# A change to a kernel

A Trainium2 kernel in raw Bass. Each change is traced through the code before it is run; then its result is given, and at the end why.

## The inputs

From the reference program:

~~~python
kernel_name = 'mk_vit_tower_postln_d1_tok_img256_r4_0890c2'
~~~

The reference program's inputs, by name, type and shape:

~~~text
x: float32 [128, 64, 64, 64]
L0_tok_ln_q_w: float32 [64]
L0_tok_ln_q_b: float32 [64]
L0_tok_Wq: float32 [64, 64]
L0_tok_ln_kv_w: float32 [64]
L0_tok_ln_kv_b: float32 [64]
L0_tok_Wkv: float32 [128, 64]
L0_tok_proj_w: float32 [64, 64]
L0_tok_proj_b: float32 [64]
L0_attn_w_qkv: float32 [64, 192]
L0_attn_w_proj: float32 [64, 64]
L0_attn_b_proj: float32 [64]
L0_attn_slopes: float32 [8]
L0_ffn_router_w: float32 [8, 64]
L0_ffn_w1: float32 [8, 64, 64]
L0_ffn_b1: float32 [8, 64]
L0_ffn_w2: float32 [8, 64, 64]
L0_ffn_b2: float32 [8, 64]
~~~

## The kernel

This version passes the check below. Parts that the changes do not touch are left out, as marked.

~~~python
from contextlib import ExitStack
import concourse.bass as bass
from concourse import mybir
ALU = mybir.AluOpType
ACT = mybir.ActivationFunctionType
AX = mybir.AxisListType.X
F32 = mybir.dt.float32
F16 = mybir.dt.float16
I32 = mybir.dt.int32
def vit_tower_kernel(nc, x, ln_q_w, ln_q_b, Wq, ln_kv_w, ln_kv_b, Wkv, proj_w, proj_b,
                     w_qkv, w_proj, b_proj, slopes, router_w, w1, b1, w2, b2, out):
    P = 128
    B, C, HH, WW = x.shape
    ST = 4
    N = ST * ST
    PX = HH * WW // 2
    HEADS = slopes.shape[0]
# ... lines 18 to 23 stand in the diff
    EPS = 1e-5
    WS = 64.0
# ... lines 26 to 28 left out
    assert (C, D, N, P) == (64, 8, 16, 128) and B % 2 == 0
    def done(i, r, lag, per, plus=0):
        if isinstance(i, int):
            return max(0, max(0, min(UNITS, 4 * i + r - lag + 1)) * per + plus)
# ... lines 33 to 41 left out
    def chain(eng, sem, base):
        n = [0]
        def link(ins):
            n[0] += 1
            ins.then_inc(sem, 1)
            eng.wait_ge(sem, base + n[0])
# ... lines 48 to 59 left out
    with ExitStack() as ctx:
        def sb(name, shape, dt=F32):
            return ctx.enter_context(nc.sbuf_tensor(name, shape, dt))
        def sem(name):
            return ctx.enter_context(nc.semaphore(name))
        ps = ctx.enter_context(nc.psum_tensor("ps", [P, 8, 512], F32))
        psf = ps[:].rearrange("p b c -> p (b c)")
        KB = ps[:, 0, :]
        CB = ps[:, 1, :]
        VB = [ps[:, 2, :], ps[:, 3, :]]
        QB = [ps[:, g, :] for g in range(4)]
        SB = ps[:, 4, :]
        B5 = ps[:, 5, :]
        B6 = ps[:, 6, :]
        B7 = ps[:, 7, :]
        B67 = ps[:, 6:8, :]
        TG = 4 * ST * 2
        sgr = SB.rearrange("p (n w) -> p n w", w=TG)
        ident = sb("ident", [P, P])
        blockmask = sb("blockmask", [P, P])
        headmask = sb("headmask", [P, SL])
        hm4 = sb("hm4", [P, 4])
        w_ckv = sb("w_ckv", [P, 3 * P])
        selk = sb("selk", [P, TG])
        selv = sb("selv", [P, TG])
        selbk = sb("selbk", [P, SL])
# ... lines 86 to 101 stand in the diff
        b1p = sb("b1p", [P, E // 2])
        b2v = sb("b2v", [P, P])
        ld2 = sem("ld2")
        with ExitStack() as early:
            def sb1(name, shape, dt=F32):
                return early.enter_context(nc.sbuf_tensor(name, shape, dt))
# ... lines 108 to 118 left out
            pos = sb1("pos", [P, 3])
            slb = sb1("slb", [P, 8])
            nsl = sb1("nsl", [P, 8])
            bprow64 = sb1("bprow64", [P, 64])
# ... lines 123 to 125 left out
            l2 = sb1("l2", [P, P])
            vs = sb1("vs", [P, 2, N * P])
            kqs = sb1("kqs", [P, ST, PX // ST])
# ... lines 129 to 131 left out
            ssq = sb1("ssq", [P, 4])
# ... lines 133 to 135 left out
            yrs = sb1("yrs", [P, N, 3])
            eps_c = sb1("eps_c", [P, 1])
            mxb = sb1("mxb", [P, SL])
            sb2 = sb1("sb2", [P, SL])
# ... lines 140 to 146 left out
            red = sb1("red", [P, P])
            qps = sb1("qps", [P, P])
            hT = sb1("hT", [P, 2, P])
# ... lines 150 to 154 left out
            VW = 4 * D + D
            vpad = sb1("vpad", [P, 2, SL * VW])
            vpl = sb1("vpl", [P, P])
            kpl = sb1("kpl", [P, P])
# ... lines 159 to 168 stand in the diff
            s_set = sem("s_set")
            s_dve0 = sem("s_dve0")
            s_act0 = sem("s_act0")
            s_pe0 = sem("s_pe0")
# ... lines 173 to 210 left out
            vk_ev = sem("vk_ev")
# ... lines 212 to 219 left out
            o_done = sem("o_done")
            oT_done = sem("oT_done")
# ... lines 222 to 229 stand in the diff
            NV = 2
            NM = 2
            def heads(ap):
                return ap.rearrange("p (m c) -> p m c", c=C)
            def row(ap, n):
                return ap.unsqueeze(0).to_broadcast([P, n])
            @block.sync
            def _(sp):
                sp.wait_ge(s_zero, 9)
                todo = [
# ... lines 240 to 245 left out
                    (bprow64[:], row(b_proj, 64)), (slb[:], row(slopes, 8)),
                ]
                for m in range(2):
                    r = slice(64 * m, 64 * m + 64)
                    todo += [
                        (pb_col[r, :], proj_b.unsqueeze(1)),
                        (w_aq[r, 64 * m:64 * m + 64], w_qkv[:, 0:64]),
# ... lines 253 to 262 stand in the diff
                    for b in range(ST):
                        sp.dma_start(xb[:, r, b * PX // ST:(b + 1) * PX // ST].rearrange("p (a w) -> p a w", w=WW),
                                     xr[r // 2, r % 2, b, bass.ds(i, 1)].rearrange("o p a w -> (o p) a w")).then_inc(
# ... lines 266 to 268 left out
                late_todo = []
                for m in range(2):
                    h = slice(64 * m, 64 * m + 64)
# ... lines 272 to 278 stand in the diff
                assert len(late_todo) == LOADS2
                for dst, src in late_todo:
                    sp.dma_start(dst, src, allow_slow_non_contiguous=True).then_inc(ld2, 16)
                with sp.Fori(1, UNITS // 4) as i:
                    for r in range(4):
                        load(i, r)
            @block.tensor
            def _(pe):
# ... lines 287 to 295 stand in the diff
                    W = 4 * D
                    def selected():
                        if there(i, r, 1):
# ... lines 299 to 301 left out
                            for b in range(ST):
                                nc.tensor.matmul(B7[b * TG:(b + 1) * TG, :], selk[:], kqs[:, b, :], start=True,
                                                 stop=False)
                            for b in range(ST):
                                mm = nc.tensor.matmul(B7[b * TG:(b + 1) * TG, :], selv[:], sqs[:, b, :],
                                                      start=False, stop=True)
                            mm.then_inc(sel_pe, 1)
# ... lines 309 to 324 left out
                    def keys(j):
# ... lines 326 to 328 left out
                        for m in range(2):
                            own = slice(m * C, (m + 1) * C)
# ... lines 331 to 333 left out
                        for m in range(2):
                            own = slice(m * C, (m + 1) * C)
                            mm = nc.tensor.matmul(CB[(1 - m) * C:(2 - m) * C, :],
                                                  w_ckv[own, m * C:(m + 1) * C], xv[own, j],
                                                  start=True, stop=True)
                        mm.then_inc(kc_pe, 1)
# ... lines 340 to 344 left out
                    def values(v):
# ... lines 346 to 348 left out
                        for d in (2 * v, 2 * v + 1):
                            for b in range(ST):
                                n = (d % 2) * ST + b
                                for m, h in ((0, 0), (1, 1), (0, 1), (1, 0)):
                                    own = slice(m * C, (m + 1) * C)
                                    mm = nc.tensor.matmul(VB[m][h * C:(h + 1) * C, n * C:(n + 1) * C],
# ... lines 355 to 357 left out
                        mm.then_inc(v_pe, 1)
                    def queries():
                        if there(i, r, -1):
                            pe.wait_ge(xs_done, done(i, r, -1, 1))
                            pe.wait_ge(vk_ev, done(i, r, 3, 2))
                            if s == 1:
                                pe.wait_ge(st_ev, pairs(i, r, 0, 2))
                            for m in range(2):
                                own = slice(m * C, (m + 1) * C)
                                mm = nc.tensor.matmul(B67[:, m, 0:P], red[own, :], w_qc[own, :], start=True, stop=True)
                            mm.then_inc(qp_pe, 1)
                    def queries_turned():
                        if there(i, r, -1):
                            pe.wait_ge(q2_done, done(i, r, -1, 1))
                            pe.wait_ge(qp_ev, done(i, r, -1, 1))
                            nc.tensor.transpose(B7[:, 0:P], q2[:], ident[:]).then_inc(tq_pe, 1)
                    def attn_qk():
                        if there(i, r, 3):
                            pe.wait_ge(hT_done, done(i, r, 3, 1))
                            nc.tensor.matmul(B6[:, 0:P], w_aq[:], hT[:, o, :], start=True, stop=True)
                            nc.tensor.matmul(B6[:, P:2 * P], w_ak[:], hT[:, o, :], start=True,
                                             stop=True).then_inc(qk_pe, 1)
                    def attn_vk():
                        if there(i, r, 3):
                            pe.wait_ge(qk_ev, done(i, r, 3, 2))
# ... lines 383 to 389 stand in the diff
                        if there(i, r, 4):
# ... lines 391 to 400 left out
                    def attend():
                        if not there(i, r, 4):
                            return
                        pe.wait_ge(lt_done, done(i, r, 5, 1))
                        pe.wait_ge(vk_ev, done(i, r, 4, 2))
                        pe.wait_ge(mask_done, done(i, r, 4, NM))
                        for jj in range(4):
                            for g in range(4):
                                at = g * 4 * VW + jj * W
                                mm = nc.tensor.matmul(B5[g * W:(g + 1) * W, 0:P], vpad[:, s, at:at + W],
                                                      sm[:, (4 * g + jj) * P:(4 * g + jj + 1) * P], start=(jj == 0),
                                                      stop=(jj == 3 and s == 0))
                        if s == 1:
                            pe.wait_ge(sb_done, pairs(i, r, -1))
                            pe.wait_ge(qd_done, pairs(i, r, -1))
                            mm = nc.tensor.matmul(B5[:, 0:P], sblk[:], qdm[:], start=False, stop=True)
                        mm.then_inc(o_done, 1)
                    def aggregated():
                        if there(i, r, 2):
                            pe.wait_ge(agg_done, done(i, r, 2, 1))
                            pe.wait_ge(qp_ev, done(i, r, -1, 1))
                            pe.wait_ge(vk_ev, done(i, r, 3, 2))
                            nc.tensor.transpose(B6[:, 0:P], aggn[:], ident[:]).then_inc(agT_pe, 1)
# ... lines 424 to 427 left out
                                             stop=True).then_inc(pj_done, 1)
# ... lines 429 to 440 stand in the diff
                    scores()
# ... lines 442 to 464 left out
            def _(act):
                nc.scalar.preload_act_table_set('natural_log_exp_and_others')
                act.wait_ge(s_dve0, 1)
# ... lines 468 to 470 left out
                nc.scalar.activation(qd_tok[:], scr[:, 2, :], ACT.Exp, scale=pos[:, 0:1]).then_inc(s_act0, 1)
                act.wait_ge(s_dve0, 2)
                def step(i, r):
                    s = r % 2
                    o = 1 - s
                    def squares(src, dst, to=None):
                        return nc.scalar.activation(src if to is None else to, src, ACT.Square, accum_out=dst)
# ... lines 478 to 482 left out
                    def values(v):
                        if there(i, r, 0):
                            act.wait_ge(v_pe, done(i, r, 1, NV, v + 1))
                            act.wait_ge(pv_ch, done(i, r, 2, ST, 2 * v + 2 - ST))
                            nc.scalar.activation(
                                vs[:, s, v * 8 * P:(v + 1) * 8 * P].rearrange("p (n m c) -> p m n c", m=2, c=C),
                                ps[:, 2:4, :].rearrange("p m (n c) -> p m n c", c=C), ACT.Copy).then_inc(vs_done, 1)
                    def gather(j):
                        if there(i, r, -1):
# ... lines 492 to 495 left out
                            nc.scalar.activation(
                                xd[:, j, :].rearrange("p (b t) -> p b t", b=ST),
                                xb[:, f, :].rearrange("p (b t d) -> p d b t", b=ST, d=ST)[:, j],
                                ACT.Copy).then_inc(xd_done, 1)
                    if there(i, r, 1):
                        act.wait_ge(sel_pe, done(i, r, 1, 1))
                        act.wait_ge(tr_pe, done(i, r, 2, 1))
                        nc.scalar.activation(ssb[:], B7, ACT.Copy).then_inc(sev_done, 1)
                    if there(i, r, 3):
# ... lines 505 to 510 left out
                        nc.scalar.activation(qT[:, o, :], B6[:, 0:P], ACT.Copy, scale=ATT_SCALE).then_inc(qk_ev, 1)
                        nc.scalar.activation(kT[:, o, :], B6[:, P:2 * P], ACT.Copy).then_inc(qk_ev, 1)
# ... lines 513 to 519 stand in the diff
                        act.wait_ge(lt_done, done(i, r, 5, 1))
                        nc.scalar.activation(
                            vpad[:, o, :].rearrange("p (m h w) -> p m h w", m=2, w=VW)[:, :, :, 0:D],
                            B67[:, :, 0:C].rearrange("p m (h d) -> p m h d", d=D), ACT.Copy).then_inc(vk_ev, 1)
                        if s == 1:
                            act.wait_ge(s_pe, pairs(i, r, -1))
# ... lines 526 to 532 stand in the diff
                        act.wait_ge(pr_done, done(i, r, 5, 1))
                        nc.scalar.activation(oT[:], B5[:, 0:P], ACT.Copy).then_inc(oT_done, 1)
                    values(0)
                    if there(i, r, -1):
                        act.wait_ge(qp_pe, done(i, r, -1, 1))
                        act.wait_ge(tq_pe, done(i, r, 0, 1))
                        nc.scalar.activation(heads(qps[:]), B67[:, :, 0:C], ACT.Copy)
# ... lines 540 to 546 stand in the diff
                    act.wait_ge(den_done, done(i, r, 2, 1))
                    act.wait_ge(newt_ch, (4 * i + r + 2) * 3)
                    act.wait_ge(qp_ev, done(i, r, -1, 1))
                    act.wait_ge(ln_sq, done(i, r, 5, 1))
                    link(nc.scalar.activation(sgr[:, 0:4, 18:19], ssq[:].unsqueeze(2), ACT.Copy))
# ... lines 552 to 577 left out
            def _(pool):
# ... lines 579 to 595 left out
                def step(i, r):
                    s = r % 2
                    o = 1 - s
                    if there(i, r, 2):
# ... lines 600 to 610 left out
                        for j in range(2):
                            pool.wait_ge(pv_ch, done(i, r, 2, ST, j - 1))
                            nc.gpsimd.tensor_tensor(pv[:, j * 4 * P:(j + 1) * 4 * P], pv[:, j * 4 * P:(j + 1) * 4 * P],
                                                    pv[:, (j + 2) * 4 * P:(j + 3) * 4 * P],
                                                    ALU.add).then_inc(pv_done, 1)
                    if there(i, r, 3):
                        pool.wait_ge(qk_ev, done(i, r, 3, 2))
                        pool.wait_ge(sc_done, done(i, r, 5, 4))
                        nc.gpsimd.tensor_tensor(
                            qm[:, o, :].rearrange("p (j c) -> p j c", c=P),
                            qT[:, o, :].unsqueeze(1).to_broadcast([P, 4, P]),
                            hm4[:].unsqueeze(2).to_broadcast([P, 4, P]), ALU.mult).then_inc(qm_done, 1)
                        pool.wait_ge(vk_ev, done(i, r, 3, 2))
                        nc.gpsimd.tensor_tensor(htok[:, o, :], htok[:, o, :], bp_row[:],
                                                ALU.add).then_inc(hb_done, 1)
                    if there(i, r, -2):
                        f = (r + 2) % 4
                        H = PX // 4
# ... lines 629 to 631 left out
                        for h in range(2):
                            ins = nc.gpsimd.tensor_tensor(xt[:, h * H:(h + 1) * H], xb[:, f, h * H:(h + 1) * H],
# ... lines 634 to 640 left out
                        nc.gpsimd.tensor_tensor(red[:], xp[:, 0, :], xp[:, 1, :], ALU.add).then_inc(xs_done, 1)
                units(pool, step)
            @block.vector
            def _(dve):
                dve.wait_ge(s_pool0, 7)
                dve.wait_ge(ld_w, 16 * LOADS)
# ... lines 647 to 656 left out
                link(V.tensor_reduce(hm4[:], headmask[:].rearrange("p (g j) -> p j g", j=4), AX, ALU.add))
# ... lines 658 to 660 left out
                link(V.tensor_copy(pos[:, 0:1], posi[:]))
                link(V.tensor_scalar(pos[:, 1:2], pos[:, 0:1], -1.0, float(P), ALU.mult, ALU.add))
                link(V.tensor_scalar(nsl[:], slb[:], -1.0, None, ALU.mult))
# ... lines 664 to 670 stand in the diff
                for j, g_at in ((0, 0), (1, 2), (2, 2)):
                    link(V.tensor_tensor(rows[:, j, :], rows[:, j, :], lnb[:, g_at, :], ALU.mult))
                    link(V.tensor_reduce(col[:, 2:3], rows[:, j, :], AX, ALU.add))
                    link(V.tensor_scalar(col[:, 3:4], col[:, 2:3], -1.0 / C, None, ALU.mult))
                    link(V.tensor_scalar(rows[:, j, :], rows[:, j, :], col[:, 3:4], None, ALU.add))
# ... lines 676 to 680 left out
                link(V.scalar_tensor_tensor(w_ckv[:, 0:P], blockmask[:], -1.0 / C, ident[:], ALU.mult, ALU.add))
                for m in range(2):
                    h = slice(m * C, (m + 1) * C)
# ... lines 684 to 694 stand in the diff
                    link(V.tensor_scalar(w_qc[h, 0:C], ps[h, 0, m * C:(m + 1) * C], 1.0 / N, None, ALU.mult))
                for j, dst in ((1, w_ckv[:, 2 * P:3 * P]), (2, w_ckv[:, P:2 * P]), (3, w_pj[:])):
# ... lines 697 to 705 stand in the diff
                    def keys(j):
                        if there(i, r, 0):
# ... lines 708 to 711 left out
                            V.tensor_tensor(kqs[:, j, :].rearrange("p (t d) -> p t d", d=ST),
# ... lines 713 to 715 left out
                    def mask(f):
                        if there(i, r, 4):
# ... lines 718 to 720 left out
                            V.tensor_tensor(sm[:, f * 1024:(f + 1) * 1024].rearrange("p (h c) -> p h c", c=P),
                                            ps[:, 2 * f:2 * f + 2, :].rearrange("p g (h c) -> p (g h) c", c=P),
                                            decay[:], ALU.mult).then_inc(mask_done, 1)
                    if there(i, r, 3):
                        dve.wait_ge(pj_done, done(i, r, 3, 1))
# ... lines 726 to 732 stand in the diff
                        dve.wait_ge(h1_done, done(i, r, 6, 1))
                        dve.wait_ge(hb_done, done(i, r, 5, 1))
# ... lines 735 to 745 stand in the diff
                    mask(1)
                    keys(0)
                    if there(i, r, 2):
                        dve.wait_ge(pv_done, done(i, r, 2, 2))
                        V.tensor_reduce(agg[:], pv[:, 0:8 * P].rearrange("p (n c) -> p c n", c=P), AX,
                                        ALU.add).then_inc(agg_ch, 1)
                        dve.wait_ge(agg_ch, done(i, r, 2, 1))
                        dve.wait_ge(agT_pe, done(i, r, 3, 1))
                        V.tensor_tensor(aggn[:].rearrange("p (j d) -> p j d", d=D),
                                        agg[:].rearrange("p (j d) -> p j d", d=D),
                                        rden[:].unsqueeze(2).to_broadcast([P, SL, D]), ALU.mult).then_inc(agg_done, 1)
# ... lines 757 to 764 left out
                    if there(i, r, -1):
                        dve.wait_ge(tq_pe, done(i, r, 0, 1))
                        for m in range(2):
                            ins = V.tensor_scalar(q2[:, m * C:(m + 1) * C], qps[:, m * C:(m + 1) * C],
                                                  yrs[:, 2 + m, 2:3], None, ALU.mult)
                        ins.then_inc(q2_done, 1)
# ... lines 771 to 775 left out
                    if there(i, r, 1):
# ... lines 777 to 779 left out
                        link(V.tensor_tensor(mxb[:], sbias, mx[:], ALU.add))
                        link(V.tensor_tensor(sb2[:], sbias, mxb[:], ALU.subtract))
                        V.tensor_tensor(sn, sn, sb2[:].unsqueeze(1).to_broadcast([P, N, SL]),
                                        ALU.add).then_inc(s3_done, 1)
# ... lines 784 to 791 stand in the diff
                        dve.wait_ge(s_pe, pairs(i, r, -1))
                        V.tensor_tensor(kd[:].rearrange("p (m h d) -> p m h d", m=2, d=D),
                                        kpl[:].rearrange("p (m h d) -> p m h d", m=2, d=D),
                                        kdec[:].unsqueeze(1).unsqueeze(3).to_broadcast([P, 2, HEADS, D]),
# ... lines 796 to 800 left out
                    if there(i, r, 1):
# ... lines 802 to 805 left out
                        V.tensor_reduce(den[:], sn.rearrange("p n j -> p j n"), AX, ALU.add).then_inc(den_done, 1)
# ... lines 807 to 811 left out
        NP = E // 2
        T = 8
        with ExitStack() as late:
            def sb2(name, shape, dt=F32):
                return late.enter_context(nc.sbuf_tensor(name, shape, dt))
            b2h = sb2("b2h", [P, P], F16)
            b2l = sb2("b2l", [P, P], F16)
            selj = sb2("selj", [P, E])
# ... lines 820 to 826 stand in the diff
            comb = sb2("comb", [P, T, E])
            cmb = sb2("cmb", [P, 2, 4, 64], F16)
            top = sb2("top", [P, 8, T])
            rank = sb2("rank", [P, E])
            st = sb2("st", [P, 2, 4 * P])
            tokT = sb2("tokT", [P, 4, 4 * P])
            cbT = sb2("cbT", [P, 2, 4 * P], F16)
            hid = sb2("hid", [P, 4, 2, 4 * P])
            yT = sb2("yT", [P, 4 * P])
            y = sb2("y", [P, 2, 4 * P])
            y2 = sb2("y2", [P, 4 * P])
            nst = sb2("nst", [P, 4, 8])
            yrs2 = sb2("yrs2", [P, 2, 8])
            outb = sb2("outb", [P, 2, 4 * P])
            z2 = sem("z2")
            w_ch = sem("w_ch")
            w_set = sem("w_set")
# ... lines 844 to 851 stand in the diff
            comb_done = sem("comb_done")
            tr_c = sem("tr_c")
# ... lines 854 to 867 left out
            UB = [ps[:, 0:2, :], ps[:, 2:4, :]]
            BB = [ps[:, 4, :], ps[:, 5, :]]
            YB = ps[:, 6, :]
            TB = ps[:, 7, :]
# ... lines 872 to 874 left out
            def gdone(i, r, lag, per, plus=0):
                if isinstance(i, int):
                    return max(0, max(0, min(G, 4 * i + r - lag + 1)) * per + plus)
                return i * (4 * per) + (r - lag + 1) * per + plus
            def gthere(i, r, lag):
                return not isinstance(i, int) or 0 <= 4 * i + r - lag < G
# ... lines 881 to 895 left out
            def _(pool):
                nc.gpsimd.memset(cmb[:], 0.0).then_inc(z2, 1)
# ... lines 898 to 910 stand in the diff
                        pool.wait_ge(out_done[s], 64 * (2 * i + (r - 2) // 2))
                        nc.gpsimd.tensor_tensor(
                            outb[:, s, :].rearrange("p (t c) -> p t c", c=C),
                            y[:, s, :].rearrange("p (t c) -> p t c", c=C),
# ... lines 915 to 921 stand in the diff
                        nc.gpsimd.tensor_tensor(y2[:], y[:, o, :], y[:, o, :], ALU.mult).then_inc(sq_done, 1)
                groups(pool, step)
            @block2.sync
            def _(sp):
                def store(i, s):
                    sp.wait_ge(y_done, i * 2 + (s + 1))
# ... lines 928 to 933 left out
                with sp.Fori(0, G // 2) as i:
                    store(i, 0)
                    store(i, 1)
                for s in range(2):
                    sp.wait_ge(out_done[s], G // 2 * 64)
            @block2.tensor
            def _(pe):
                pe.wait_ge(ld2, 16 * LOADS2)
# ... lines 942 to 967 stand in the diff
                        mm.then_inc(tr_c, 1)
                def up(i, r, p, ahead=0):
                    if gthere(i, r, -ahead):
                        pe.wait_ge(gelu_done, gdone(i, r, -ahead, NP, p - NP - 1))
                        if p == 0:
                            pe.wait_ge(ev_t, gdone(i, r, -ahead, 1))
                        for m in range(2):
                            h = slice(64 * m, 64 * m + 64)
                            mm = nc.tensor.matmul(UB[p % 2][:, m, :], w1p[h, p, :], tokT[h, (r + ahead) % 4, :],
                                                  start=True, stop=True)
                        mm.then_inc(up_done, 1)
# ... lines 979 to 994 left out
                def down(i, r, p, back=0):
                    if gthere(i, r, back):
                        pe.wait_ge(hc_done, gdone(i, r, back, 2 * NP, 2 * p + 2 - 2 * NP))
                        for m in range(2):
                            h = slice(64 * m, 64 * m + 64)
                            mm = nc.tensor.matmul(YB[h, :], w2p[:, p, :], hid[:, p, m, :], start=False,
                                                  stop=(p == NP - 1), skip_group_check=True)
                        mm.then_inc(dn_done, 1)
                def turn_back(i, r):
                    if gthere(i, r, 1):
                        pe.wait_ge(ev_c, gdone(i, r, -1, 1))
                        pe.wait_ge(ev_yt, gdone(i, r, 1, 1))
                        for k in range(4):
                            mm = nc.tensor.transpose(TB[:, k * P:(k + 1) * P], yT[:, k * P:(k + 1) * P], ident[:])
                        mm.then_inc(tr_y, 1)
                def step(i, r):
                    up(i, r, 1)
                    turn_tokens(i, r)
# ... lines 1013 to 1019 stand in the diff
                    up(i, r, 3)
# ... lines 1021 to 1029 left out
            def _(act):
                act.wait_ge(ld2, 16 * LOADS2)
                def tokens(i, r):
# ... lines 1033 to 1044 stand in the diff
                        act.wait_ge(comb_done, gdone(i, r, -1, 1))
                        nc.scalar.activation(top[:, 5, :], top[:, 4, :], ACT.Tanh, scale=0.5).then_inc(th_done, 1)
                def weights(i, r):
                    if gthere(i, r, -1):
                        act.wait_ge(tr_c, gdone(i, r, -1, 1))
                        nc.scalar.activation(cbT[0:64, 1 - r % 2, :], TB[0:64, :], ACT.Copy).then_inc(ev_c, 1)
                def gelu(i, r, p, ahead=0):
                    if gthere(i, r, -ahead):
                        act.wait_ge(up_done, gdone(i, r, -ahead, NP, p + 1 - NP))
                        act.wait_ge(dn_done, gdone(i, r, 1 - ahead, NP, p + 1 - NP))
                        nc.scalar.activation(hid[:, p, :, :], UB[p % 2], ACT.Gelu,
                                             bias=b1p[:, p:p + 1]).then_inc(gelu_done, 1)
                def summed(i, r):
                    if gthere(i, r, 1):
                        act.wait_ge(dn_done, gdone(i, r, 1, NP))
                        act.wait_ge(tr_y, gdone(i, r, 2, 1))
                        nc.scalar.activation(yT[:], YB, ACT.Copy, scale=0.5).then_inc(ev_yt, 1)
                def turned(i, r):
                    if gthere(i, r, 1):
                        act.wait_ge(tr_y, gdone(i, r, 1, 1))
                        act.wait_ge(y_done, gdone(i, r, 3, 1))
                        nc.scalar.activation(y[:, 1 - r % 2, :], TB, ACT.Copy).then_inc(ev_y, 1)
                def step(i, r):
                    gelu(i, r, 1)
# ... lines 1069 to 1075 stand in the diff
                    gelu(i, r, 0, 1)
                    halves(i, r)
                groups(act, step)
            @block2.vector
            def _(dve):
                V = nc.vector
                dve.wait_ge(z2, 1 + E)
                dve.wait_ge(ld2, 16 * LOADS2)
# ... lines 1084 to 1092 left out
                link(V.tensor_tensor(selj[:], selj[:], ident[:, 32 + E:32 + 2 * E], ALU.add))
                link(V.tensor_copy(ident16[:], ident[:]))
                V.tensor_copy(sel[:], selj[:].unsqueeze(2).to_broadcast([P, E, C])).then_inc(w_set, 1)
                def over_e(ap):
                    return ap.unsqueeze(2).to_broadcast([P, T, E])
                rank_b = rank[:].unsqueeze(1).to_broadcast([P, T, E])
                first, at1, second, at2, gap, half, share1, share2 = [top[:, j, :] for j in range(8)]
                def choose(i, r):
# ... lines 1101 to 1108 stand in the diff
                    link(V.tensor_tensor(ra[:], ra[:], rank_b, ALU.mult))
                    link(V.tensor_reduce(at1, ra[:], AX, ALU.max))
                    link(V.tensor_tensor(ra[:], ra[:], over_e(at1), ALU.is_equal))
                    link(V.scalar_tensor_tensor(rest[:], ra[:], -3.0e38, l, ALU.mult, ALU.add))
# ... lines 1113 to 1119 left out
                def share(i, r):
# ... lines 1121 to 1133 left out
                    V.tensor_tensor(cg[:, :, E:2 * E], comb[:], cg[:, :, 0:E],
                                    ALU.subtract).then_inc(comb_done, 1)
# ... lines 1136 to 1190 left out
~~~

## The check

Each version is built for the chip and then run in the instruction-level simulator with its race detector on. The run must end, and the outputs must be finite and agree with the reference within bounds. A version can fail by a data race, a semaphore race, a deadlock, NaN or inf, wrong values, a read of memory that it has not written, or a refusal by the build. The simulator fills memory that was never written with NaN and refuses most reads of bytes that still belong to an earlier tile.

## Change 1, to the kernel above

~~~diff
--- before.py
+++ after.py
@@ -18,6 +18,7 @@
     D = C // HEADS
     E = router_w.shape[0]
     SL = 2 * HEADS
+    CR = C + E
     UNITS = B
     TOK_SCALE = float(C) ** -0.5
     ATT_SCALE = float(D) ** -0.5
@@ -86,16 +87,16 @@
         w_qc = sb("w_qc", [P, P])
         w_pj = sb("w_pj", [P, P])
         w_aq = sb("w_aq", [P, P])
-        w_av = sb("w_av", [P, 3 * C])
+        w_av = sb("w_av", [P, 2 * C + CR])
         w_ak = sb("w_ak", [P, P])
-        w_ap = sb("w_ap", [P, P])
-        bp_row = sb("bp_row", [P, P])
+        w_ap = sb("w_ap", [P, 2 * CR])
+        bp_row = sb("bp_row", [P, 2 * CR])
         bv_col = sb("bv_col", [P, 1])
         pb_col = sb("pb_col", [P, 1])
         decay = sb("decay", [P, HEADS, P])
         kdec = sb("kdec", [P, HEADS])
         qdec = sb("qdec", [P, P])
-        h1 = sb("h1", [P, UNITS, P])
+        h1 = sb("h1", [P, UNITS, 2 * CR])
         w1p = sb("w1p", [P, E // 2, P])
         w2p = sb("w2p", [P, E // 2, C])
         rt = sb("rt", [P, 2 * E])
@@ -159,10 +160,10 @@
             kd = sb1("kd", [P, P])
             qdm = sb1("qdm", [P, P])
             sblk = sb1("sblk", [P, P])
-            htok = sb1("htok", [P, 2, P])
+            htok = sb1("htok", [P, 2, 2 * CR])
             qm = sb1("qm", [P, 2, 4 * P])
             oT = sb1("oT", [P, P])
-            lt = sb1("lt", [P, P])
+            lt = sb1("lt", [P, 2 * CR])
             ld_w = sem("ld_w")
             s_zero = sem("s_zero")
             s_pool0 = sem("s_pool0")
@@ -222,8 +223,8 @@
             pr_done = sem("pr_done")
             lt_done = sem("lt_done")
             h1_done = sem("h1_done")
-            LOADS = 26
-            LOADS2 = 2 * (4 * (E // 2) + 1 + 2)
+            LOADS = 28
+            LOADS2 = 2 * (4 * (E // 2) + 2)
             block = early.enter_context(nc.Block())
             xr = x.rearrange("(i q n) c (s a b) w -> q s b i (n c) a w", q=2, n=2, s=2, b=ST)
             NL = ST
@@ -253,10 +254,11 @@
                         (w_av[r, 0:C], w_qkv[:, 128:192]),
                         (w_av[r, C:2 * C], w_qkv[:, 64:128]),
                         (w_ak[r, 64 * m:64 * m + 64], w_qkv[:, 64:128]),
-                        (w_ap[r, 64 * m:64 * m + 64], w_proj),
+                        (w_ap[r, CR * m:CR * m + C], w_proj),
                     ]
+                    todo += [(rt[r, m * E:(m + 1) * E], router_w.rearrange("e c -> c e"))]
                 for dst, src in todo:
-                    sp.dma_start(dst, src).then_inc(ld_w, 16)
+                    sp.dma_start(dst, src, allow_slow_non_contiguous=True).then_inc(ld_w, 16)
                 assert len(todo) == LOADS
                 def load(i, r):
                     sp.wait_ge(kc_pe, done(i, r, 4, ST))
@@ -272,7 +274,6 @@
                     for p in range(E // 2):
                         late_todo += [(w1p[h, p, 0:C], w1[2 * p, :, :]), (w1p[h, p, C:P], w1[2 * p + 1, :, :]),
                                       (w2p[h, p, :], w2[2 * p + m, :, :]), (b1p[h, p:p + 1], b1[2 * p + m, :].unsqueeze(1))]
-                    late_todo += [(rt[h, m * E:(m + 1) * E], router_w.rearrange("e c -> c e"))]
                     for hl in range(2):
                         at = 32 * m + hl * E
                         late_todo += [(b2v[at:at + E, h], b2)]
@@ -287,9 +288,15 @@
                 pe.wait_ge(s_dve0, 1)
                 for j in range(4):
                     nc.tensor.transpose(ps[:, 0, j * P:(j + 1) * P], cat[:, j, :], ident[:])
+                for j in range(2):
+                    nc.tensor.transpose(ps[:, 2, j * P:(j + 1) * P], kqs[:, 0, j * P:(j + 1) * P], ident[:])
                 pe.wait_ge(s_act0, 1)
                 nc.tensor.transpose(ps[:, 1, 2 * P:3 * P], qd_tok[:], ident[:]).then_inc(s_pe0, 1)
                 pe.wait_ge(s_dve0, 2)
+                for j, t in enumerate((kqs[:, 1, 0:P], w_ckv[:, 0:P], kqs[:, 1, P:2 * P])):
+                    mm = nc.tensor.matmul(ps[:, 3, j * 2 * E:(j + 1) * 2 * E], t, rt[:], start=True, stop=True)
+                mm.then_inc(s_pe0, 1)
+                pe.wait_ge(s_dve0, 3)
                 def step(i, r):
                     s = r % 2
                     o = 1 - s
@@ -383,7 +390,7 @@
                             pe.wait_ge(sev_done, done(i, r, 1, 1))
                             for m in range(2):
                                 own = slice(m * C, (m + 1) * C)
-                                mm = nc.tensor.matmul(B67[:, m, 0:3 * C], hT[own, o, :], w_av[own, :], start=True,
+                                mm = nc.tensor.matmul(B67[:, m, 0:2 * C + CR], hT[own, o, :], w_av[own, :], start=True,
                                                       stop=True)
                             mm.then_inc(vk_pe, 1)
                     def scores():
@@ -429,12 +436,12 @@
                     def attended():
                         if there(i, r, 4):
                             pe.wait_ge(oT_done, done(i, r, 4, 1))
-                            nc.tensor.matmul(B5[:, P:2 * P], oT[:], w_ap[:], start=True, stop=True).then_inc(pr_done, 1)
+                            nc.tensor.matmul(B5[:, P:P + 2 * CR], oT[:], w_ap[:], start=True, stop=True).then_inc(pr_done, 1)
                     def state():
                         if there(i, r, 5) and s == 1:
                             pe.wait_ge(kd_done, pairs(i, r, -1))
                             pe.wait_ge(oT_done, done(i, r, 5, 1))
-                            nc.tensor.matmul(B5[:, 2 * P:3 * P], kd[:], vpl[:], start=True,
+                            nc.tensor.matmul(B5[:, 3 * P:4 * P], kd[:], vpl[:], start=True,
                                              stop=True).then_inc(s_pe, 1)
                     state()
                     selected()
@@ -513,7 +520,7 @@
                     if there(i, r, 5):
                         act.wait_ge(lt_done, done(i, r, 5, 1))
                         for m in range(2):
-                            ins = squares(lt[:, m * C:(m + 1) * C], ssq[:, m:m + 1], l2[:, m * C:(m + 1) * C])
+                            ins = squares(lt[:, m * CR:m * CR + C], ssq[:, m:m + 1], l2[:, m * C:(m + 1) * C])
                         ins.then_inc(ln_sq, 1)
                     if there(i, r, 3):
                         act.wait_ge(vk_pe, done(i, r, 3, 1))
@@ -526,7 +533,8 @@
                             act.wait_ge(kd_done, pairs(i, r, -1))
                             nc.scalar.activation(heads(vpl[:]), B67[:, :, 0:C], ACT.Copy).then_inc(st_ev, 1)
                             nc.scalar.activation(heads(kpl[:]), B67[:, :, C:2 * C], ACT.Copy).then_inc(st_ev, 1)
-                        nc.scalar.activation(heads(htok[:, o, :]), B67[:, :, 2 * C:3 * C], ACT.Copy).then_inc(vk_ev, 1)
+                        nc.scalar.activation(htok[:, o, :].rearrange("p (m c) -> p m c", c=CR),
+                                             B67[:, :, 2 * C:2 * C + CR], ACT.Copy).then_inc(vk_ev, 1)
                     centred(0)
                     if there(i, r, 4):
                         act.wait_ge(o_done, done(i, r, 4, 1))
@@ -540,7 +548,7 @@
                         for m in range(2):
                             ins = squares(B67[:, m, C:2 * C], ssq[:, 2 + m:3 + m], l2[:, m * C:(m + 1) * C])
                         ins.then_inc(qp_ev, 1)
-                        nc.scalar.activation(h1[:, bass.ds(4 * i + r + 1, 1), :], red[:].unsqueeze(1),
+                        nc.scalar.activation(h1[:, bass.ds(4 * i + r + 1, 1), 0:P], red[:].unsqueeze(1),
                                              ACT.Copy, scale=1.0 / N).then_inc(rcp_done, 1)
                     link, n = chain(act, rs_ch, (4 * i + r + 2) * 4)
                     act.wait_ge(tr_pe, done(i, r, 1, 1))
@@ -664,7 +672,7 @@
                 for m in range(2):
                     link(V.tensor_copy(scr[:, 2, m * C:(m + 1) * C].rearrange("p (h d) -> p h d", d=D),
                                        nsl[:].unsqueeze(2).to_broadcast([P, HEADS, D])))
-                    link(V.tensor_copy(bp_row[:, m * C:(m + 1) * C], bprow64[:]))
+                    link(V.tensor_copy(bp_row[:, m * CR:m * CR + C], bprow64[:]))
                 for j, b_at, dst in ((0, 1, col[:, 0:1]), (1, 3, col[:, 1:2]), (2, 3, bv_col[:])):
                     link(V.tensor_tensor(scr[:, 3, 0:C], rows[:, j, :], lnb[:, b_at, :], ALU.mult))
                     link(V.tensor_reduce(dst, scr[:, 3, 0:C], AX, ALU.add))
@@ -684,11 +692,13 @@
                     link(V.tensor_scalar(w_qc[h, C:2 * C], w_ckv[h, m * C:(m + 1) * C], 1.0 / N, None, ALU.mult))
                     link(V.tensor_copy(w_av[h, 2 * C:3 * C], w_ckv[h, m * C:(m + 1) * C]))
                 for t in (w_ap, bp_row):
-                    th = t[:].rearrange("p (m c) -> p m c", c=C)
+                    th = t[:].rearrange("p (m c) -> p m c", c=CR)[:, :, 0:C]
                     link(V.tensor_reduce(col[:, 4:6], th, AX, ALU.add))
                     link(V.tensor_scalar(col[:, 6:8], col[:, 4:6], -1.0 / C, None, ALU.mult))
                     link(V.tensor_tensor(th, th, col[:, 6:8].unsqueeze(2).to_broadcast([P, 2, C]), ALU.add))
-                V.tensor_copy(pos[:, 2:3], pos[:, 1:2]).then_inc(s_dve0, 1)
+                link(V.tensor_copy(heads(kqs[:, 0, 0:P]), w_ap[:].rearrange("p (m c) -> p m c", c=CR)[:, :, 0:C]))
+                V.tensor_copy(heads(kqs[:, 0, P:2 * P]),
+                              bp_row[:].rearrange("p (m c) -> p m c", c=CR)[:, :, 0:C]).then_inc(s_dve0, 1)
                 dve.wait_ge(s_pe0, 1)
                 for m in range(2):
                     h = slice(m * C, (m + 1) * C)
@@ -697,9 +707,18 @@
                     link(V.tensor_tensor(dst, ps[:, 0, j * P:(j + 1) * P], blockmask[:], ALU.mult))
                 link(V.tensor_scalar(w_ckv[:, P:3 * P], w_ckv[:, P:3 * P], WS, None, ALU.mult))
                 link(V.tensor_copy(qdec[:], ps[:, 1, 2 * P:3 * P]))
+                link(V.tensor_copy(kqs[:, 1, 0:2 * P], ps[:, 2, 0:2 * P]))
                 V.tensor_tensor(decay[:], decay[:], tril[:].unsqueeze(1).to_broadcast([P, HEADS, P]),
                                 ALU.mult).then_inc(s_dve0, 1)
-                dve.wait_ge(s_dve0, 2)
+                dve.wait_ge(s_pe0, 2)
+                for t, j in ((w_ap, 0), (bp_row, 2)):
+                    link(V.tensor_copy(t[:].rearrange("p (m c) -> p m c", c=CR)[:, :, C:CR],
+                                       ps[:, 3, j * 2 * E:(j + 1) * 2 * E].rearrange("p (m e) -> p m e", e=E)))
+                for m in range(2):
+                    h = slice(m * C, (m + 1) * C)
+                    ins = V.tensor_copy(w_av[h, 3 * C:2 * C + CR], ps[h, 3, (2 + m) * E:(3 + m) * E])
+                ins.then_inc(s_dve0, 1)
+                dve.wait_ge(s_dve0, 3)
                 def step(i, r):
                     s = r % 2
                     o = 1 - s
@@ -726,7 +745,7 @@
                         dve.wait_ge(vk_pe, done(i, r, 5, 1))
                         dve.wait_ge(rcp_done, done(i, r, 3, 1))
                         V.scalar_tensor_tensor(hT[:, o, :].unsqueeze(1), B6[:, P:2 * P].unsqueeze(1), pb_col[:, 0:1],
-                                               h1[:, bass.ds(4 * i + r - 3, 1), :],
+                                               h1[:, bass.ds(4 * i + r - 3, 1), 0:P],
                                                ALU.add, ALU.add).then_inc(hT_done, 1)
                     if there(i, r, 5):
                         dve.wait_ge(pr_done, done(i, r, 5, 1))
@@ -735,11 +754,11 @@
                         dve.wait_ge(ln_sq, done(i, r, 6, 1))
                         if s == 1:
                             dve.wait_ge(s_pe, pairs(i, r, -1))
-                        V.tensor_tensor(lt[:], B5[:, P:2 * P], htok[:, o, :], ALU.add).then_inc(lt_done, 1)
+                        V.tensor_tensor(lt[:], B5[:, P:P + 2 * CR], htok[:, o, :], ALU.add).then_inc(lt_done, 1)
                         if s == 1:
                             dve.wait_ge(o_done, done(i, r, 5, 1))
                             V.tensor_tensor(sblk[:].rearrange("p (j d) -> p j d", d=D),
-                                            B5[:, 2 * P:3 * P].rearrange("p (j d) -> p j d", d=D),
+                                            B5[:, 3 * P:4 * P].rearrange("p (j d) -> p j d", d=D),
                                             headmask[:].unsqueeze(2).to_broadcast([P, SL, D]),
                                             ALU.mult).then_inc(sb_done, 1)
                     mask(0)
@@ -784,8 +803,8 @@
                     keys(3)
                     if there(i, r, 5):
                         for m in range(2):
-                            ins = V.tensor_scalar(h1[:, bass.ds(4 * i + r - 5, 1), m * C:(m + 1) * C],
-                                                  lt[:, m * C:(m + 1) * C].unsqueeze(1), yrs[:, m, 2:3], None, ALU.mult)
+                            ins = V.tensor_scalar(h1[:, bass.ds(4 * i + r - 5, 1), m * CR:(m + 1) * CR],
+                                                  lt[:, m * CR:(m + 1) * CR].unsqueeze(1), yrs[:, m, 2:3], None, ALU.mult)
                         ins.then_inc(h1_done, 1)
                     if there(i, r, 3) and s == 1:
                         dve.wait_ge(st_ev, pairs(i, r, 0, 2))
@@ -820,7 +839,6 @@
             sel = sb2("sel", [P, E, C], F16)
             ident16 = sb2("ident16", [P, P], F16)
             wst = sb2("wst", [P, 2, NP])
-            lg = sb2("lg", [P, 2, T, E])
             ra = sb2("ra", [P, T, E])
             rb = sb2("rb", [P, T, E])
             rest = sb2("rest", [P, T, E])
@@ -844,8 +862,6 @@
             st_b = sem("st_b")
             tr_t = sem("tr_t")
             ev_t = sem("ev_t")
-            lg_pe = sem("lg_pe")
-            lg_done = sem("lg_done")
             rt_ch = sem("rt_ch")
             gap_done = sem("gap_done")
             th_done = sem("th_done")
@@ -898,13 +914,14 @@
                 for e in range(E):
                     nc.gpsimd.memset(rank[:, e:e + 1], float(E - e)).then_inc(z2, 1)
                 def tokens_of(i, r, ahead):
-                    return h1[:, bass.ds(i * 16 + 4 * (r + ahead), 4), :]
+                    return h1[:, bass.ds(i * 16 + 4 * (r + ahead), 4), :].rearrange(
+                        "p k (m c) -> p k m c", c=CR)[:, :, :, 0:C]
                 def step(i, r):
                     s = r % 2
                     o = 1 - s
                     if gthere(i, r, -3):
                         pool.wait_ge(tr_t, gdone(i, r, -1, 1))
-                        nc.gpsimd.tensor_copy(st[:, o, :].rearrange("p (k c) -> p k c", c=P),
+                        nc.gpsimd.tensor_copy(st[:, o, :].rearrange("p (k m c) -> p k m c", m=2, c=C),
                                               tokens_of(i, r, 3)).then_inc(st_b, 1)
                     if gthere(i, r, 2):
                         pool.wait_ge(y_ch, gdone(i, r, 2, YCH))
@@ -915,7 +932,7 @@
                             yrs2[:, s, :].unsqueeze(2).to_broadcast([P, T, C]), ALU.mult).then_inc(y_done, 1)
                     if gthere(i, r, 1):
                         pool.wait_ge(ev_y, gdone(i, r, 1, 1))
-                        yv = y[:, o, :].rearrange("p (k c) -> p k c", c=P)
+                        yv = y[:, o, :].rearrange("p (k m c) -> p k m c", m=2, c=C)
                         nc.gpsimd.tensor_tensor(yv, yv, tokens_of(i, r, -1), ALU.add).then_inc(add_done, 1)
                         pool.wait_ge(add_done, gdone(i, r, 1, 1))
                         pool.wait_ge(y_ch, gdone(i, r, 2, YCH, 1 - YCH))
@@ -942,26 +959,18 @@
                 def turn_tokens(i, r):
                     if gthere(i, r, -2):
                         pe.wait_ge(st_b, gdone(i, r, -2, 1))
-                        pe.wait_ge(lg_done, gdone(i, r, -1, 1))
                         pe.wait_ge(ev_c, gdone(i, r, 0, 1))
                         pe.wait_ge(ev_y, gdone(i, r, 2, 1))
                         for k in range(4):
                             mm = nc.tensor.transpose(TB[:, k * P:(k + 1) * P], st[:, r % 2, k * P:(k + 1) * P],
                                                      ident[:])
                         mm.then_inc(tr_t, 1)
-                def logits(i, r):
-                    if gthere(i, r, -2):
-                        pe.wait_ge(ev_t, gdone(i, r, -2, 1))
-                        for k in range(4):
-                            mm = nc.tensor.matmul(TB[:, k * 2 * E:(k + 1) * 2 * E],
-                                                  tokT[:, (r + 2) % 4, k * P:(k + 1) * P], rt[:], start=True, stop=True)
-                        mm.then_inc(lg_pe, 1)
                 def turn_weights(i, r):
                     if gthere(i, r, -1):
                         if isinstance(i, int) and 4 * i + r == -1:
                             pe.wait_ge(w_set, 1)
                         pe.wait_ge(comb_done, gdone(i, r, -1, 1))
-                        pe.wait_ge(lg_done, gdone(i, r, -2, 1))
+                        pe.wait_ge(ev_t, gdone(i, r, -2, 1))
                         for k in range(4):
                             mm = nc.tensor.matmul(TB[0:64, k * P:(k + 1) * P], cmb[:, 1 - r % 2, k, :], ident16[:],
                                                   start=True, stop=True)
@@ -1013,7 +1022,6 @@
                     spread(i, r, 0)
                     down(i, r, NP - 1, 1)
                     up(i, r, 2)
-                    logits(i, r)
                     spread(i, r, 1)
                     bias2(i, r)
                     down(i, r, 0)
@@ -1033,12 +1041,6 @@
                     if gthere(i, r, -2):
                         act.wait_ge(tr_t, gdone(i, r, -2, 1))
                         nc.scalar.activation(tokT[:, (r + 2) % 4, :], TB, ACT.Copy).then_inc(ev_t, 1)
-                def logits(i, r):
-                    if gthere(i, r, -2):
-                        act.wait_ge(lg_pe, gdone(i, r, -2, 1))
-                        act.wait_ge(comb_done, gdone(i, r, 0, 1))
-                        nc.scalar.activation(lg[:, r % 2, :, :].rearrange("p t e -> p (t e)"), TB[:, 0:T * E],
-                                             ACT.Copy).then_inc(lg_done, 1)
                 def halves(i, r):
                     if gthere(i, r, -2):
                         act.wait_ge(gap_done, gdone(i, r, -2, 1))
@@ -1069,7 +1071,6 @@
                     tokens(i, r)
                     summed(i, r)
                     gelu(i, r, 2)
-                    logits(i, r)
                     gelu(i, r, 3)
                     weights(i, r)
                     turned(i, r)
@@ -1101,8 +1102,7 @@
                     if not gthere(i, r, -2):
                         return
                     link, n = chain(dve, rt_ch, gdone(i, r, -1, RCH))
-                    l = lg[:, r % 2, :, :]
-                    dve.wait_ge(lg_done, gdone(i, r, -2, 1))
+                    l = h1[:, bass.ds(i * 16 + 4 * (r + 2), 4), :].rearrange("p k (m c) -> p (k m) c", c=CR)[:, :, C:CR]
                     dve.wait_ge(comb_done, gdone(i, r, -1, 1))
                     link(V.tensor_reduce(first, l, AX, ALU.max))
                     link(V.tensor_tensor(ra[:], l, over_e(first), ALU.is_equal))
~~~

### Trace

1. Hunks in order.
 - Setup: `CR = C + E` added. `w_av`, `w_ap`, `bp_row`, `h1`, `htok`, `lt` widened.
 - Loads: `LOADS` 26 to 28, `LOADS2` loses 2, and the `rt` load moves into `todo`.
 - Setup PE: two transposes into bank 2, three matmuls into bank 3, `s_pe0` 2, `s_dve0` 3.
 - Block 1: `attn_vk` output widened. `attended` goes to B5 columns P:P+2*CR and `state` to 3P:4P. Squares, `htok` copy, `h1` writes and reads, `lt` add and `sblk` follow.
 - Setup DVE: staging through `kqs`, then router columns of `w_ap`, `bp_row`, `w_av`.
 - Block 2: `lg`, `lg_pe`, `lg_done` and both `logits` functions removed. `tokens_of` is strided. `turn_tokens` loses `lg_done`, `turn_weights` waits on `ev_t` instead, and `choose` reads logits from `h1`.

2. Sizes. `hid` has 4 entries indexed by `p < NP`, which fits NP = 4, E = 8, CR = 72. Then `w_av` is 200 wide, and `w_ap`, `lt`, `htok` and `bp_row` are 144. B67 uses 200 of 512 columns per bank. In B5: o is 0:128, the projection 128:272, state 384:512. These are disjoint and inside one bank.

3. Load counts. `todo` gains one entry per m, so 26+2 = 28. `late_todo` per m is 4*4 plus 2 `b2v` rows = 18, and `LOADS2` = 2*(16+2) = 36. Both agree. DVE waits `16 * LOADS` before raising `s_dve0`, so PE sees `rt` loaded. The zeroing of the off-diagonal blocks of `rt` is in left-out lines.

4. Setup arithmetic. `kqs[:, 0, 0:P]` holds centred `w_ap`. Its transpose reaches bank 2, then `kqs[:, 1, 0:P]`, and as lhsT it gives w_ap @ rt at columns 0:16. The middle matmul gives centring @ rt at 16:32, read as `ps[h, 3, (2 + m) * E:(3 + m) * E]`. The bias gives 32:48, read with j = 2. B7 rows take 512 columns from `kqs[:, b, :]`, so 256 columns fit.

5. Does setup order hold? The first `kqs` copy is linked and the second raises `s_dve0` to 1. The transposes end with `s_pe0` = 1. The bank 2 copy is linked before `s_dve0` = 2, PE writes bank 3 after 2, and DVE reads it after `s_pe0` = 2. PE enters its steps only after `s_dve0` = 3. ACT goes on at 2, but its visible PSUM reads wait for step increments of PE, and its visible PSUM write goes to bank 4. Closed by `pe.wait_ge(s_dve0, 3)`.

6. Values. `lt` becomes the centred sum in 64 columns plus its router product in 8, and `h1` multiplies all 72 by the same `yrs[:, m, 2:3]`. Squares cover only `m * CR:m * CR + C`. The logits equal normalised token @ rt. In `choose`, k has stride 144 and m stride 72, so `(k m)` merges to stride 72 with 8 entries, in the old order k, m. `h1` has no printed writer in block 2.

7. B5 ordering in block 1. The `lt` read still waits `pr_done`, and `s_pe` on odd steps; `attend` waits `lt_done`, and `sb_done` on odd steps. The moved state columns keep the same waits.

8. `choose` lost `lg_done`. Could DVE overwrite `cmb` before PE read it two groups earlier? Whether `share` waits on PE directly is in left-out lines. Its input from ACT, `th_done` for group g, is issued in `halves` after `weights` of the same step, which waited for `tr_c` of group g-1. ScalarE is strict FIFO, so if `share` waits `th_done` the reuse is ordered.

9. Now bank 7 (TB), where `turn_tokens`, `turn_weights` and `turn_back` take turns. Middle step n = 4i+r: `turn_tokens` writes group n+2 and ACT reads it with `ev_t`. `turn_weights` waits `ev_t` at n+3 and writes group n+1. `turn_back` waits `ev_c`. At step n+1 `turn_tokens` waits `ev_c` to n+2, covering group n+1, and `ev_y` to n, covering group n-1. The steady rotation closes.

10. First trips, where guards drop functions. Step n = -2 (i = -1, r = 2):
 - `turn_tokens`: `gthere(i, r, -2)` is group 0, present. Waits `st_b` >= 1, `ev_c` >= 0, `ev_y` >= 0, writes TB, raises `tr_t` to 1.
 - `turn_weights`: `gthere(i, r, -1)` is group -1, absent, so its `ev_t` wait is not emitted.
 - `turn_back` is absent. `up(..., 0, 1)` would concern group -1, also absent, so its `ev_t` wait is missing too.
 
11. Step n = -1 (r = 3): `up(i, r, 1)` is group -1, absent. `turn_tokens` for group 1 waits `st_b` >= gdone(-2) = 2, `ev_c` >= gdone(0) = 0, `ev_y` >= 0. It then writes all 512 columns of TB again. ACT's `tokens` for group 0 waits only `tr_t` >= 1 and reads TB, raising `ev_t` to 1. Nothing printed makes PE wait for that increment before the second write.

12. Could `st_b` = 2 imply `ev_t` = 1? Pool writes group 1 at its step -2 after `tr_t` >= gdone(-1) = 0. Pool therefore fills both halves of `st` without ACT or PE, so no chain exists. The removed line `pe.wait_ge(lg_done, gdone(i, r, -1, 1))` gave >= 1 here and was the closing wait; the removed PE `logits` wait on `ev_t` also gave it at step -2. Left-out lines 1021 to 1029 hold the rest of the step, but each visible function with an `ev_t` wait is guarded out at step -2.

13. Effect. PE transposes write bank 7 while ACT may be reading it. The Trainium skill's PSUM page says PE write against ScalarE read on one bank and quadrant raises a collision, and the bank must be guarded by semaphore. `turn_weights` at step -1 waits `ev_t` >= 2, after the damage. On a schedule where PE wins, `tokT` for group 0 also gets group 1 data.

14. Deadlock check. `turn_weights` waits for `ev_t` of group n+2, whose `tr_t` PE issued earlier in the same step and whose ACT reader precedes `weights`. No cycle.

15. Weighing. Setup, layout and counts hold as far as printed. The unordered pair at the prologue, ACT `tokens` for group 0 against PE `turn_tokens` for group 1 on TB, exists on every schedule as a missing order. The forecast is a data race on PSUM bank 7.

Verdict before the run: it fails with a data race (chance of passing: 9 in 100).

### Result

The version failed with a data race.

~~~text
PsumBankConflict: PSUM bank conflict (core 0): Activation READ(ps) and the earlier PE WRITE(ps) both use PSUM bank 7, partitions 0-31, and nothing orders them: the earlier instruction is PE instruction #15890 and engine Activation is only synchronized with PE instructions through #15886.
Prior Instruction I-6829 :  PE Matmult out=[dt.float32@ps_set+3968:[[4096, 128], [1, 128]]] in=[dt.float32@ident_set:[[128, 128], [1, 128]], dt.float32@st_set+896:[[1024, 128], [1, 128]]] start_tensor_calc=True stop_tensor_calc=True is_transpose=True tile_size=(128, 128) tile_position=(0, 0)  update:S[tr_t]++1
Current Instruction I-7708 : ACT Activation wait:S[tr_t]>=1 out=[dt.float32@tokT_set:[[2048, 128], [1, 512]]] in=[dt.float32@ps_set+3584:[[4096, 128], [1, 512]], 0, 1, 0] func=ActivationFunctionType.Copy  update:S[ev_t]++1
~~~

## Trying a fix

Step 11 found this. Activation's `wait:S[tr_t]>=1` read of bank 7 is `tokens` for group 0; PE #15890 is a later `turn_tokens` transpose, and #15886 closes group 0. `turn_tokens` must again wait for the previous group's copy, now counted by `ev_t`.

~~~diff
--- before.py
+++ after.py
@@ -960,4 +960,5 @@
                     if gthere(i, r, -2):
                         pe.wait_ge(st_b, gdone(i, r, -2, 1))
+                        pe.wait_ge(ev_t, gdone(i, r, -1, 1))
                         pe.wait_ge(ev_c, gdone(i, r, 0, 1))
                         pe.wait_ge(ev_y, gdone(i, r, 2, 1))
~~~

At step -1 the count is 1, so group 1's transposes start after ACT has copied group 0 out of bank 7. In the steady steps `ev_c` already implies the wait. ACT's copy depends only on `tr_t` of the earlier step, so no cycle arises. What remains is a hidden second fault: `cmb` reuse likely rests on `share` waiting for `th_done`, and the router values are not yet compared. Passing is clearly likelier. Chance of passing: 87 in 100.

The patched version passed the check.

The check passed with the one added wait, and no second fault showed; the patched version was not run on a chip. The patch cures the fault: ACT's copy of group 0 ends before PE rewrites the bank. It gives up only that overlap in the prologue, since `ev_c` already implies the order from step 0 on, and it keeps the whole change. The forecast's remark on `cmb` guessed at the left-out `share`, as its "likely" says.

## Why change 1 failed

The Trainium skill's PSUM page gives the rule: a TensorE write and a ScalarE read in one bank and quadrant must be ordered by semaphore; on a chip an overlap means a collision error and wrong data. Before the change, the removed `pe.wait_ge(lg_done, gdone(i, r, -1, 1))` and the wait for `ev_t` in PE's `logits` protected these lines.

The trace in hindsight. The forecast was right. Steps 10 to 13 decided it, and they hold: the guards drop every printed `ev_t` wait of PE at step -2, and the waits left at step -1 do not imply the copy.

Step 3 left the zeroing of `rt` open, step 8 the waits of `share`, and step 12 the unprinted PE lines. The failing run settles the last: no such line orders the pair. The patched version, which differs by one wait, supports the widened layout, the load counts and the `cmb` reuse in the simulator.

To carry over. When a stage that shared a PSUM bank is removed and its wait is moved to another guarded function, evaluate the guards and wait values for the prologue trips: a wait that closes the steady rotation may be absent there.
